# A change to a kernel

A Trainium2 kernel in raw Bass. Each change is traced through the code before it is run; then its result is given, and at the end why.

## The inputs

From the reference program:

~~~python
kernel_name = 'mk_sandwich_d1_jaxref_r8_fc14f4'
~~~

The reference program's inputs, by name, type and shape:

~~~text
L0_attn_hidden_states: float32 [2, 1024, 512]
L0_attn_w_in: float32 [1284, 512]
L0_attn_conv_w: float32 [768, 4]
L0_attn_conv_b: float32 [768]
L0_attn_A_log: float32 [4]
L0_attn_D: float32 [4]
L0_attn_dt_bias: float32 [4]
L0_attn_w_out: float32 [512, 512]
L0_attn_ln1_w: float32 [512]
L0_attn_ln2_w: float32 [512]
L0_attn_gate_w: float32 [1792, 512]
L0_attn_up_w: float32 [1792, 512]
L0_attn_down_w: float32 [512, 1792]
L0_ffn_W_res: float32 [16, 512]
L0_ffn_W_pre: float32 [4, 512]
L0_ffn_W_post: float32 [4, 512]
L0_ffn_H_res_base: float32 [4, 4]
L0_ffn_H_pre_base: float32 [4]
L0_ffn_H_post_base: float32 [4]
L0_ffn_gate: float32 [1]
L0_ffn_W_branch: float32 [128, 128]
~~~

## The kernel

This version passes the check below. Parts that the changes do not touch are left out, as marked.

~~~python
from contextlib import ExitStack
import concourse.bass as bass
from concourse import mybir
F32 = mybir.dt.float32
F32R = mybir.dt.float32r
ACT = mybir.ActivationFunctionType
ALU = mybir.AluOpType
AX = mybir.AxisListType
P = 128
D = 512
KD = D // P
H = 4
INTER = 1792
NJ = INTER // P
TOK = 2048
BATCHES = 2
TA = 256
CA = TA // P
NA = TOK // TA
TB = 512
CB = TB // P
NB = TOK // TB
NXBC = 6
TAPS = 4
HALO = TAPS - 1
NPAIR = 5
# ... lines 27 to 30 left out
MASKED = -1.0e30
SHIFT = 80.0
# ... lines 33 to 39 stand in the diff
        return ap[m]
    names = " ".join("bcde"[:len(ap.shape) - 2])
    return ap[bass.ds(m, 1)].rearrange(f"a p {names} -> (a p) {names}") if len(ap.shape) == 3 else \
        ap[bass.ds(m, 1)].squeeze(0)
class Steps:
    def __init__(self, eng, sem, per_tile):
        self.eng, self.sem, self.per_tile, self.k, self.m = eng, sem, per_tile, 0, 0
# ... lines 47 to 57 left out
def mamba_mlp_mhc(nc, x, w_in, w_dt, conv_w, conv_b, w_out, gate_w, up_w, down_w, ln_w,
                  rows, w_logit, w_branch, out):
    DT = 18
    h_scr = nc.dram_tensor("h_scr", (NA, P, CA, D), F32, kind="Internal").ap()
    h2t_scr = nc.dram_tensor("h2t_scr", (NA, P, KD, TA), F32, kind="Internal").ap()
    x_a = x.rearrange("(m t p) d -> m p t d", t=CA, p=P)
# ... lines 64 to 67 left out
    with ExitStack() as whole:
        def sem(name):
# ... lines 70 to 75 stand in the diff
        ln_sb = sb(whole, "ln_sb", [P, 2 * KD])
        halfc = sb(whole, "halfc", [P, CB])
        idle = sb(whole, "idle", [P, 1])
        epsc = sb(whole, "epsc", [P, CB])
# ... lines 80 to 95 stand in the diff
            wout_sb = sb(st, "wout_sb", [P, H, D])
            convw_sb = sb(st, "convw_sb", [P, NXBC, TAPS])
            convb_sb = sb(st, "convb_sb", [P, NXBC])
            a_rate = sb(st, "a_rate", [P, 2 * H])
            x_t = sb(st, "x_t", [P, 2, CA, D])
            h0 = sb(st, "h0", [P, 2, CA, D])
            u = sb(st, "u", [P, CA, D])
            u_hi = sb(st, "u_hi", [P, KD, TA], F32R)
            u_lo = sb(st, "u_lo", [P, KD, TA], F32R)
            xraw = sb(st, "xraw", [P, NXBC, HALO + TA])
            xbc = sb(st, "xbc", [P, 2, NXBC, TA])
            xbc_tanh = sb(st, "xbc_tanh", [P, NXBC * TA])
            z_tanh = sb(st, "z_tanh", [P, 2, 2 * TA])
            zs = sb(st, "zs", [P, 2, H, TA])
# ... lines 110 to 119 left out
            h2t = sb(st, "h2t", [P, KD, TA])
# ... lines 121 to 139 left out
            wk = sb(st, "wk", [P, H])
            b_tp, b_ip = banks[0:2], banks[2:4]
# ... lines 142 to 148 stand in the diff
            su_g = sem("setup_gpsimd_steps")
            su_a = sem("setup_scalar_steps")
            x_in = [sem("x_loaded_even"), sem("x_loaded_odd")]
# ... lines 152 to 191 left out
            rms_step = sem("h_rms_steps")
            h2_ready = sem("h2_ready")
# ... lines 194 to 223 stand in the diff
                    def store(m):
                        sp.wait_ge(h2_ready, m * CA + CA)
                        sp.dma_start(at_tile(h_scr, m), h[:, :, :]).then_inc(a_out, 16)
                        sp.wait_ge(h2t_ready, m * 2 + 2)
                        sp.dma_start(at_tile(h2t_scr, m), h2t[:, :, :]).then_inc(a_out, 16)
                    with sp.Fori(0, NA // 2 - 1) as b:
# ... lines 230 to 235 left out
                    sp.wait_ge(a_out, 32 * NA)
                @block.gpsimd
                def _(pool):
                    g = nc.gpsimd
                    n = 0
                    def after(ins):
                        nonlocal n
                        n += 1
                        ins.then_inc(su_g, 1)
                        pool.wait_ge(su_g, n)
# ... lines 246 to 311 left out
                    def h_rms(m):
                        pool.wait_ge(ss_ready, m * CA + CA)
                        pool.wait_ge(h2_ready, m * CA)
                        g.tensor_tensor(msq[:, :], ss[:, :], epsc[:, 0:CA], ALU.add)\
# ... lines 316 to 324 stand in the diff
                            x_weighted(m, c)
                        h_rms(m)
                    ln_scales(0)
                    ln_scales(1)
                    with pool.Fori(0, NA // 2 - 1) as b:
                        for q in range(2):
                            m = b * 2 + q
                            scan(m, q, True)
                            ln_scales(m + 2)
                    scan(NA - 2, 0, True)
                    scan(NA - 1, 1, False)
# ... lines 336 to 342 stand in the diff
                        for i in range(2):
                            act.wait_ge(ut_done, m * 2 + i + 1)
                            act.wait_ge(dtp_done, m) if not isinstance(m, int) or m > 0 else None
                            a.copy(u_hi[:, 2 * i:2 * i + 2, :],
                                   b_tp[i][:, :].rearrange("p (k q) -> p k q", k=2)).then_inc(uh_ready, 1)
                    def conv_in(m, g):
                        act.wait_ge(ip_done, m * NPAIR + g + 1)
                        act.wait_ge(halo_ready, m + 1)
                        a.copy(xraw[:, 2 * g:2 * g + 2, HALO:HALO + TA],
                               b_ip[(QOF[0] + g) % 2][:, :].rearrange("p (k q) -> p k q", k=2))\
                            .then_inc(xraw_ready, 1)
                    def z_th(m, q, i):
                        act.wait_ge(ip_done, m * NPAIR + 3 + i + 1)
                        act.wait_ge(zs_ready, m * 2 + i - 1) if not (isinstance(m, int) and m == 0 and i < 1 + 1) else None
                        a.activation(z_tanh[:, i, :], b_ip[(q + 3 + i) % 2][:, :], ACT.Tanh, scale=0.5)\
                            .then_inc(ztanh, 1)
                    def dt_e(m):
                        act.wait_ge(dt_step, m * DT + 2)
                        a.activation(e1[:, :], nabs[:, :], ACT.Exp).then_inc(dt_exp, 1)
# ... lines 362 to 367 left out
                    def tok_major(m, c):
# ... lines 369 to 371 left out
                        a.copy(xb_tok[:, :], b_misc[:, 0:2 * P + H]).then_inc(xb_ready, 1)
                    def exp_cs(m, c):
# ... lines 374 to 377 left out
                        a.activation(ecs[:, :], b_cs[:, :], ACT.Exp).then_inc(ecs_ready, 1)
                    def decays(m, c):
                        act.wait_ge(diff_done, m * CA + c + 1)
                        a.activation(wt[:, :], wt[:, :], ACT.Exp).then_inc(e_ready, 1)
                        a.activation(decay[:, :], decay[:, :], ACT.Exp).then_inc(e_ready, 1)
                    def square_sum(m, c):
                        act.wait_ge(h_ready, m * CA + c + 1)
                        if not (isinstance(m, int) and m == 0):
                            act.wait_ge(h2t_done, m * 2)
                            act.wait_ge(rms_step, m * 2)
                        a.activation(h2[:, c, :], h[:, c, :], ACT.Square, scale=float(D) ** -0.5,
                                     accum_out=ss[:, c:c + 1])\
                            .then_inc(ss_ready, 1)
                    def h2t_copy(m):
                        for i in range(2):
# ... lines 393 to 417 stand in the diff
                            conv_in(m, g)
                        for i in range(2):
# ... lines 420 to 424 left out
                    def body(m, q, nxt):
                        QOF[0] = 1 - q
                        if nxt:
# ... lines 428 to 431 left out
                        if nxt:
# ... lines 433 to 435 left out
                        tok_major(m, 1)
                        exp_cs(m, 1)
# ... lines 438 to 443 stand in the diff
                            dt_e(m + 1)
                            xbc_th(m + 1, 1 - q)
# ... lines 446 to 450 left out
                    body(NA - 2, 0, True)
                    body(NA - 1, 1, False)
# ... lines 453 to 473 stand in the diff
                            v.bn_stats(st6[:, t, :], x_t[:, q, t, :]).then_inc(stats, 1)
                        dve.wait_ge(stats, m * CA + CA)
# ... lines 476 to 478 left out
                    def normalize(m, q):
                        dve.wait_ge(scales, m * 7 + 7)
                        if not (isinstance(m, int) and m == 0):
                            dve.wait_ge(ut_done, m * 2)
                        for t in range(CA):
                            v.tensor_scalar(h0[:, q, t, :], x_t[:, q, t, :], mom[:, t, 0:1], rstd[:, t:t + 1],
                                            ALU.subtract, ALU.mult).then_inc(h0_ready, 1)
                        for t in range(CA):
                            v.tensor_scalar(u[:, t, :], x_t[:, q, t, :], mom[:, t, 0:1], rr[:, t:t + 1],
                                            ALU.subtract, ALU.mult).then_inc(u_ready, 1)
                    def u_low(m):
                        for i in range(2):
                            dve.wait_ge(uh_ready, m * 2 + i + 1)
                            v.tensor_tensor(u_lo[:, 2 * i:2 * i + 2, :],
                                            b_tp[i][:, :].rearrange("p (k q) -> p k q", k=2),
                                            u_hi[:, 2 * i:2 * i + 2, :].bitcast(F32), ALU.subtract)\
                                .then_inc(ul_ready, 1)
                    def conv(m, q, g):
# ... lines 497 to 501 left out
                        for tap in range(TAPS - 1, -1, -1):
                            for ch in (2 * g, 2 * g + 1):
                                src = xraw[:, ch, tap:tap + TA]
# ... lines 505 to 552 left out
                    def differences(m, c):
# ... lines 554 to 561 left out
                        v.tensor_tensor(wt[:, :], heads(b_cs[:, :])[:, :, P - 1], xb_tok[:, 2 * P:2 * P + H],
                                        ALU.subtract).then_inc(diff_done, 1)
                    def decay_scores(m, q, c):
# ... lines 565 to 571 left out
                        for hh in range(H):
                            ins = v.scalar_tensor_tensor(decay[:, hh * P:hh * P + P], b_g[:, hh * P:hh * P + P],
# ... lines 574 to 576 left out
                    def y_gate(m, q, c):
# ... lines 578 to 580 left out
                        for hh in range(H):
                            ins = v.scalar_tensor_tensor(y[:, hh * P:hh * P + P], xbc[:, q, 0, c * P:c * P + P],
# ... lines 583 to 588 left out
                    def state_update(m, q, c):
# ... lines 590 to 592 left out
                        for hh in range(H):
                            ins = v.scalar_tensor_tensor(state[:, hh * P:hh * P + P], state[:, hh * P:hh * P + P],
                                                         ecs[:, hh * P + P - 1:hh * P + P],
                                                         b_cs[:, hh * P:hh * P + P], ALU.mult, ALU.add)
                        if last:
                            ins.then_inc(state_raw, 1)
                            dve.wait_ge(state_raw, (m + 1) // 2 if isinstance(m, int) else QH[0] + 1)
                            ins = v.tensor_scalar(state[:, :], state[:, :], keep[:, bass.ds(m + 1, 1)], None,
                                                  ALU.mult)
                        ins.then_inc(s_upd, 1)
                    def residual(m, q, c):
                        dve.wait_ge(o_done, m * CA + c + 1)
                        if not (isinstance(m, int) and m == 0):
# ... lines 606 to 610 left out
                            v.tensor_scalar(h2[:, t, :], h[:, t, :], rh[:, t:t + 1], None, ALU.mult)\
                                .then_inc(h2_ready, 1)
# ... lines 613 to 642 stand in the diff
                    z_silu(0, 0, 0)
# ... lines 644 to 646 left out
                    def body(m, q, nxt, nxt2):
                        if nxt:
                            u_low(m + 1)
                        differences(m, 0)
                        decay_scores(m, q, 0)
                        if nxt:
# ... lines 653 to 655 left out
                        if nxt:
# ... lines 657 to 682 left out
                def _(pe):
                    t_ = nc.tensor
                    def u_transpose(m):
                        pe.wait_ge(u_ready, m * CA + CA)
                        if not (isinstance(m, int) and m == 0):
                            pe.wait_ge(ul_ready, m * 2)
                            if not (isinstance(m, int) and m == 1):
                                pe.wait_ge(h2t_ready, (m - 1) * 2)
# ... lines 691 to 758 left out
                    def out_proj(m, c):
                        pe.wait_ge(yg_ready, m * CA + c + 1)
                        for hh in range(H):
                            ins = t_.matmul(b_g[:, :], y[:, hh * P:hh * P + P], wout_sb[:, hh, :],
                                            start=(hh == 0), stop=(hh == H - 1))
                        ins.then_inc(o_done, 1)
                    def h2_transpose(m):
                        pe.wait_ge(h2_ready, m * CA + CA)
                        for i in range(2):
                            for k in range(2):
                                for t in range(CA):
                                    ins = t_.transpose(b_tp[i][:, k * TA + t * P:k * TA + t * P + P],
                                                       h2[:, t, (2 * i + k) * P:(2 * i + k + 1) * P], ident[:, :])
# ... lines 772 to 781 stand in the diff
                            u_transpose(m + 1)
                        scan_in(m, q, 0)
                        if nxt:
# ... lines 785 to 787 left out
                        if nxt:
# ... lines 789 to 791 left out
                        if nxt:
                            in_proj(m + 1, 1 - q, 3)
                        scan_out(m, 1)
                        if nxt:
# ... lines 796 to 802 left out
                    body(NA - 2, 0, True)
# ... lines 804 to 810 stand in the diff
            h2_lo = sb(st, "h2_lo", [P, KD, TB], F32R)
# ... lines 812 to 815 left out
            glu = sb(st, "glu", [P, 2, TB])
# ... lines 817 to 823 stand in the diff
            eye = sb(st, "eye", [P, 4, 2, 4])
# ... lines 825 to 843 left out
            b_gate, b_up = banks[0], banks[1]
# ... lines 845 to 851 stand in the diff
            h2_in = sem("h2t_loaded")
            hm_in = sem("h_loaded")
            xb_in = sem("x_again_loaded")
            hh_ready = sem("h2_hi_ready")
            hl_ready = sem("h2_lo_ready")
# ... lines 857 to 889 left out
            with nc.Block() as block:
                @block.sync
                def _(sp):
                    def load_h2(m):
                        if not (isinstance(m, int) and m == 0):
                            sp.wait_ge(hl_ready, m * KD)
                        for uu in range(2):
                            sp.dma_start(h2_raw[:, :, uu * TA:uu * TA + TA],
                                         at_tile(h2t_scr_b[:, uu], m)).then_inc(h2_in, 16)
                    def load_hm(m):
                        if not (isinstance(m, int) and m == 0):
                            sp.wait_ge(x1_ready, m * CB)
                        for uu in range(2):
                            sp.dma_start(hm[:, 2 * uu:2 * uu + 2, :], at_tile(h_scr_b[:, uu], m))\
                                .then_inc(hm_in, 16)
                    def load_x(m):
                        if not (isinstance(m, int) and m == 0):
                            sp.wait_ge(fin, m * CB)
                        sp.dma_start(x1[:, :, :], at_tile(x_b, m)).then_inc(xb_in, 16)
                    def store(m):
# ... lines 910 to 923 stand in the diff
                    with sp.Fori(1, NB - 1) as m:
# ... lines 925 to 932 left out
                    sp.wait_ge(b_out, 16 * TOK // P)
                @block.gpsimd
                def _(pool):
# ... lines 936 to 990 left out
                    def final_add(m, t):
                        pool.wait_ge(fin_n, m * CB + t + 1)
                        g.tensor_tensor(mix[:, t, :], mix[:, t, :], x1[:, t, :], ALU.add)\
                            .then_inc(fin, 1)
                    def mhc(m):
# ... lines 996 to 1004 left out
                    with pool.Fori(0, NB) as m:
                        mhc(m)
# ... lines 1007 to 1023 stand in the diff
                        for k in range(KD):
                            a.copy(h2_hi[:, k, :], h2_raw[:, k, :]).then_inc(hh_ready, 1)
                    def gate_silu(m, j):
                        act.wait_ge(gate_done, m * NJ + j + 1)
                        if not (isinstance(m, int) and m * NJ + j == 0):
                            act.wait_ge(glu_ready, m * NJ + j)
                        a.activation(th[:, :], b_gate[:, :], ACT.Silu).then_inc(th_ready, 1)
                    def tr_copy(m, t):
                        i = m * CB + t
                        act.wait_ge(xt_done, i + 1)
                        if not (isinstance(m, int) and i == 0):
                            act.wait_ge(lg_done, i)
                        a.copy(tr[:, :], b_tr[:, :]).then_inc(xt_ready, 1)
                    def softmax_exp(m):
                        act.wait_ge(sm_in, m + 1)
                        a.activation(sm[:, :, :], sm[:, :, :], ACT.Exp).then_inc(sm_exp, 1)
                    def sink_exp(m):
                        act.wait_ge(z_in, m * 2 + 2)
                        a.activation(ze[:, :, :, :], zl[:, :, :, :], ACT.Exp).then_inc(z_exp, 1)
                        act.wait_ge(z_in, m * 2 + 2)
                        a.activation(pm[:, :, :, :], pm[:, :, :, :], ACT.Exp).then_inc(z_exp, 1)
                    def xpre_copy(m, t):
# ... lines 1046 to 1051 left out
                        a.copy(tr[:, 0:P], b_lg[:, 0:P]).then_inc(xpt_ready, 1)
                    def branch_share(m, t):
                        i = m * CB + t
                        act.wait_ge(br_done, i + 1)
                        for ii in range(4):
                            ins = a.activation(mix[:, t, ii * P:ii * P + P], b_lg[:, P:2 * P], ACT.Copy,
                                               scale=sm[:, t, 4 + ii:5 + ii])
                        ins.then_inc(ym_ready, 1)
                    def mix_norm(m, t):
                        i = m * CB + t
                        act.wait_ge(lnf, i * 4 + 4)
                        a.activation(mix[:, t, :], mix[:, t, :], ACT.Identity, bias=fs[:, t:t + 1],
                                     scale=fr[:, t:t + 1]).then_inc(fin_n, 1)
                    def body(m, mlp, mhc, c):
                        for j in range(NJ):
# ... lines 1067 to 1072 stand in the diff
                                if j == 2:
                                    tr_copy(c, 2)
# ... lines 1075 to 1080 left out
                        if mlp:
                            h2_high(m + 1) if not isinstance(m, int) or m < NB - 1 else None
                        if mhc:
# ... lines 1084 to 1089 left out
                    body(0, False, True, NB - 1)
                @block.vector
# ... lines 1092 to 1111 stand in the diff
                        n += 1
                        ins.then_inc(b_su, 1)
                        dve.wait_ge(b_su, n)
                    dve.wait_ge(b_su, 1)
                    after(v.tensor_scalar(sg[:, 1:2], sg[:, 0:1], 1.0, None, ALU.add))
                    after(v.reciprocal(sg[:, 2:3], sg[:, 1:2]))
                    after(v.tensor_scalar(sg[:, 3:4], sg[:, 2:3], -1.0, 1.0, ALU.mult, ALU.add))
                    after(v.memset(eye[:, :, :, :], 0.0))
                    for i in range(4):
                        after(v.tensor_scalar(eye[:, i, :, i], eye[:, i, :, i], sg[:, 3:4], None, ALU.add))
                    def h2_low(m):
                        for k in range(KD):
                            dve.wait_ge(hh_ready, m * KD + k + 1)
                            v.tensor_tensor(h2_lo[:, k, :], h2_raw[:, k, :], h2_hi[:, k, :].bitcast(F32),
                                            ALU.subtract).then_inc(hl_ready, 1)
# ... lines 1127 to 1134 left out
                    def mlp_out(m):
                        dve.wait_ge(down_done, m * NJ + NJ)
# ... lines 1137 to 1145 left out
                    def norm_out(m):
# ... lines 1147 to 1154 left out
                        for t in range(CB):
                            v.tensor_scalar(hm[:, t, :], hm[:, t, :], bm[:, t, 0:1], br[:, t:t + 1],
                                            ALU.subtract, ALU.mult).then_inc(nb_ready, 1)
                    def streams(m):
# ... lines 1159 to 1166 left out
                        for t in range(CB):
                            v.tensor_scalar(xn[:, t, :], x1[:, t, :], bm[:, t, 0:1], br[:, t:t + 1],
                                            ALU.subtract, ALU.mult).then_inc(xn_ready, 1)
                    def logits(m):
# ... lines 1171 to 1180 left out
                        v.tensor_tensor(sm4, pp, mx.broadcast_to([P, CB, 2, 4]), ALU.subtract).then_inc(sm_in, 1)
# ... lines 1182 to 1189 left out
                        for c in range(2):
                            v.scalar_tensor_tensor(flat_i(pm, c), flat_i(zl, c), SHIFT, col_b(c),
                                                   ALU.add, ALU.subtract).then_inc(z_in, 1)
# ... lines 1193 to 1237 left out
                    def x_pre(m):
                        if not (isinstance(m, int) and m == 0):
                            dve.wait_ge(b_out, m * 16 * CB)
                        for t0 in range(0, CB, 2):
                            for n4 in range(4):
                                for t in (t0, t0 + 1):
                                    src, wgt = xn[:, t, n4 * P:n4 * P + P], sm[:, t, n4:n4 + 1]
# ... lines 1245 to 1248 left out
                                    ins = v.scalar_tensor_tensor(mix[:, t, 0:P], src, wgt, mix[:, t, 0:P],
# ... lines 1250 to 1254 left out
                    def mix_stats(m, t):
                        step(v.bn_stats(f6[:, t, :], mix[:, t, :]), wait=False)
# ... lines 1257 to 1281 left out
                    def body(m, mlp, mhc, c):
                        if mhc:
                            dve.sem_clear(c_step)
                            s.begin(0)
# ... lines 1286 to 1291 stand in the diff
                                if j == 0:
                                    streams(c)
# ... lines 1294 to 1325 left out
                def _(pe):
                    t_ = nc.tensor
                    def product(m, j, bank, w_hi, w_lo, signal, fresh=False, midway=None):
                        n = 0
                        for k in range(KD):
                            if k == KD // 2 and midway:
                                midway()
                            if fresh:
                                pe.wait_ge(hl_ready, m * KD + k + 1)
# ... lines 1335 to 1339 left out
                    def gate(m, j, midway=None):
                        i = m * NJ + j
                        if not (isinstance(m, int) and i == 0):
                            pe.wait_ge(th_ready, i)
                        product(m, j, b_gate, gate_hi, gate_lo, gate_done, j == 0, midway)
                    def up(m, j, first, midway=None):
                        i = m * NJ + j
                        if first:
                            pe.wait_ge(up_l, j + 1)
                        if not (isinstance(m, int) and i == 0):
                            pe.wait_ge(glu_ready, i)
                        product(m, j, b_up, up_hi, up_lo, up_done, midway=midway)
                    def down(m, j):
# ... lines 1353 to 1362 stand in the diff
                        ins.then_inc(down_done, 1)
                    def stream_transpose(c, t):
                        i = c * CB + t
                        pe.wait_ge(xn_ready, i + 1)
                        if not (isinstance(c, int) and i == 0):
# ... lines 1368 to 1370 left out
                        ins.then_inc(xt_done, 1)
                    def stream_logits(c, t):
# ... lines 1373 to 1378 stand in the diff
                                            wlog[:, k, :], start=(k == 0), stop=(k == KD - 1))
                        ins.then_inc(lg_done, 1)
                    def branch_transpose(c, t):
# ... lines 1382 to 1385 left out
                        t_.transpose(b_lg[:, 0:P], mix[:, t, 0:P], ident[:, :]).then_inc(xpt_done, 1)
# ... lines 1387 to 1390 left out
                    def body(m, mlp, mhc, c, first):
# ... lines 1392 to 1421 left out
def kernel(**inputs):
# ... lines 1423 to 1429 left out
    w_in = i["L0_attn_w_in"].T
# ... lines 1431 to 1452 left out
    for name, a in feeds.items():
        a = _np.ascontiguousarray(a)
        arrays[f"in_{name}"] = a
        args.append(nc.dram_tensor(f"in_{name}", a.shape, _mybir.dt.from_np(a.dtype), kind="ExternalInput").ap())
    args.append(nc.dram_tensor("out_0", (TOK, D), F32, kind="ExternalOutput").ap())
# ... lines 1458 to 1460 left out
~~~

## The check

Each version is built for the chip and then run in the instruction-level simulator with its race detector on. The run must end, and the outputs must be finite and agree with the reference within bounds. A version can fail by a data race, a semaphore race, a deadlock, NaN or inf, wrong values, a read of memory that it has not written, or a refusal by the build. The simulator fills memory that was never written with NaN and refuses most reads of bytes that still belong to an earlier tile. The race detector takes semaphore waits and drains, with what follows from them, as order. Queue order serves between TensorE's matmuls and transposes, except in the row-tile case below; on another engine it does not order a compute instruction's write after an earlier compute instruction's read, whatever the distance. It also counts as data races, when nothing orders them, two engines on one PSUM bank and 32-partition quadrant, reads included; two matmuls from different row tiles of one tiling mode into one bank and quadrant; and two Pool instructions in which different Q7 cores both read or both write the same 16 partitions, the cores being counted from each operand's start partition. A wait on an engine's compute instruction covers its earlier compute instructions. Most reads of SBUF or PSUM bytes last written under another tensor's name are refused, padding included.

## Change 1, to the kernel above

~~~diff
--- before.py
+++ after.py
@@ -33,7 +33,7 @@
 SCALE_UP = 5.5406223843935098e34
 LN1P_TERMS = 8
 SU_G = 15
-SU_V = 4
+SU_V = 5
 CSTEPS = 2 * CB + (2 * CB + 7) + 3 + 6 + 6 * (2 * SINK - 1) + 3 * CB + 16 * (CB - 1) + CB
 def at_tile(ap, m):
     if isinstance(m, int):
@@ -70,6 +70,10 @@
             return whole.enter_context(nc.semaphore(name))
         def sb(stack, name, shape, dt=F32):
             return stack.enter_context(nc.sbuf_tensor(name, shape, dt))
+        def over_raw(stack, name, shape):
+            with nc.sbuf_tensor(f"{name}_raw", shape, F32) as raw:
+                pass
+            return sb(stack, f"{name}_lo", shape, F32R), raw
         ident = sb(whole, "ident", [P, P])
         rows_sb = sb(whole, "rows_sb", [P, 64])
         NR = rows.shape[1]
@@ -80,16 +84,15 @@
         epsm = sb(whole, "epsm", [P, CB])
         zeroc = sb(whole, "zeroc", [P, 1])
         gate_hi = sb(whole, "gate_hi", [P, NJ, KD * P], F32R)
-        gate_lo = sb(whole, "gate_lo", [P, NJ, KD * P], F32R)
+        gate_lo, gate_raw = over_raw(whole, "gate", [P, NJ, KD * P])
         banks = [whole.enter_context(nc.psum_tensor(f"bank{i}", [P, 512], F32)) for i in range(8)]
         with ExitStack() as st:
             tri = sb(st, "tri", [P, P])
             negmask = sb(st, "negmask", [P, P])
             ones = sb(st, "ones", [P, P])
             keep = sb(st, "keep", [P, NA + 1])
-            w_raw = sb(st, "w_raw", [P, 2, 4 * P])
             win_hi = sb(st, "win_hi", [P, KD, 2 * NPAIR * P], F32R)
-            win_lo = sb(st, "win_lo", [P, KD, 2 * NPAIR * P], F32R)
+            win_lo, win_raw = over_raw(st, "win", [P, KD, 2 * NPAIR * P])
             wdt_raw = sb(st, "wdt_raw", [P, KD, H])
             wdt_hi = sb(st, "wdt_hi", [P, KD, H], F32R)
             wdt_lo = sb(st, "wdt_lo", [P, KD, H], F32R)
@@ -142,7 +145,11 @@
             b_cs, b_g, b_y, b_misc = banks[4], banks[5], banks[6], banks[7]
             DT0 = 264
             c_in = sem("constants_loaded")
-            wraw_in = [sem("raw_weight_loaded_0"), sem("raw_weight_loaded_1")]
+            ln_in = sem("norm_weights_loaded")
+            win_in = [sem(f"w_in_chunk{k}_loaded") for k in range(KD)]
+            gate_in = sem("gate_weights_loaded")
+            ghi = sem("gate_hi_ready")
+            glo = sem("gate_lo_ready")
             whi = sem("weight_hi_ready")
             wlo = sem("weight_lo_ready")
             su_v = sem("setup_vector_steps")
@@ -194,30 +201,20 @@
             h2t_done = sem("h2_transposed")
             h2t_ready = sem("h2t_copied")
             a_out = sem("block_a_stored")
-            PIN = 2 * NPAIR * P // 512 * KD + (KD if (2 * NPAIR * P) % 512 else 0)
-            pieces = []
-            for k in range(KD):
-                for c0 in range(0, 2 * NPAIR * P, 512):
-                    pieces.append(("in", k, c0, min(512, 2 * NPAIR * P - c0)))
-            for j in range(NJ):
-                pieces.append(("gate", j, 0, KD * P))
-            assert len(pieces) - NJ == PIN
             with nc.Block() as block:
                 @block.sync
                 def _(sp):
-                    sp.dma_start(ln_sb[:, :], ln_w).then_inc(c_in, 16)
+                    sp.dma_start(ln_sb[:, :], ln_w).then_inc(ln_in, 16)
+                    sp.dma_start(x_t[:, 0, :, :], x_a[0]).then_inc(x_in[0], 16)
+                    for k in range(KD):
+                        sp.dma_start(win_raw[:, k, :], w_in[:, k, :]).then_inc(win_in[k], 16)
                     sp.dma_start(rows_sb[:, 0:NR], rows.broadcast_to([P, NR])).then_inc(c_in, 16)
                     sp.dma_start(convw_sb[:, :, :], conv_w).then_inc(c_in, 16)
                     sp.dma_start(convb_sb[:, :], conv_b).then_inc(c_in, 16)
                     sp.dma_start(wdt_raw[:, :, :], w_dt).then_inc(c_in, 16)
+                    sp.dma_start(x_t[:, 1, :, :], x_a[1]).then_inc(x_in[1], 16)
                     sp.dma_start(wout_sb[:, :, :], w_out).then_inc(c_in, 16)
-                    for m in range(2):
-                        sp.dma_start(x_t[:, m, :, :], x_a[m]).then_inc(x_in[m], 16)
-                    for n, (kind, a, c0, w) in enumerate(pieces):
-                        if n >= 2:
-                            sp.wait_ge(wlo, n - 1)
-                        src = w_in[:, a, c0:c0 + w] if kind == "in" else gate_w[:, a, :]
-                        sp.dma_start(w_raw[:, n % 2, 0:w], src).then_inc(wraw_in[n % 2], 16)
+                    sp.dma_start(gate_raw[:, :, :], gate_w).then_inc(gate_in, 16)
                     def load_x(m, q):
                         sp.wait_ge(u_ready, (m - 2) * CA + CA)
                         sp.dma_start(x_t[:, q, :, :], at_tile(x_a, m)).then_inc(x_in[q], 16)
@@ -316,9 +313,15 @@
                             .then_inc(rms_step, 1)
                         pool.wait_ge(rms_step, m * 2 + 1)
                         g.tensor_tensor(rh[:, :], msq[:, :], halfc[:, 0:CA], ALU.pow).then_inc(rms_step, 1)
+                    def gate_low(m):
+                        pool.wait_ge(ghi, m + 1)
+                        two = slice(2 * m, 2 * m + 2) if isinstance(m, int) else bass.ds(m * 2, 2)
+                        g.tensor_tensor(gate_lo[:, two, :], gate_raw[:, two, :],
+                                        gate_hi[:, two, :].bitcast(F32), ALU.subtract).then_inc(glo, 1)
                     def scan(m, q, nxt):
                         if nxt:
                             halo(m + 1)
+                            gate_low(m)
                         for c in range(CA):
                             a_tri(m, q, c)
                             c_decayed(m, q, c)
@@ -336,7 +339,16 @@
                 @block.scalar
                 def _(act):
                     a = nc.scalar
-                    act.wait_ge(c_in, 96)
+                    act.wait_ge(ln_in, 16)
+                    for k in range(KD):
+                        act.wait_ge(win_in[k], 16)
+                        a.activation(win_hi[:, k, :], win_raw[:, k, :], ACT.Copy,
+                                     scale=ln_sb[:, k:k + 1]).then_inc(whi, 1)
+                    act.wait_ge(c_in, 80)
+                    for k in range(KD):
+                        ins = a.activation(wdt_hi[:, k, :], wdt_raw[:, k, :], ACT.Copy,
+                                           scale=ln_sb[:, k:k + 1])
+                    ins.then_inc(su_a, 1)
                     a.activation(a_rate[:, 0:H], rows_sb[:, 0:H], ACT.Exp).then_inc(su_a, 1)
                     a.activation(a_rate[:, H:2 * H], rows_sb[:, 0:H], ACT.Exp).then_inc(su_a, 1)
                     def u_high(m):
@@ -393,25 +405,15 @@
                             act.wait_ge(h2t_done, m * 2 + i + 1)
                             if not (isinstance(m, int) and m == 0):
                                 act.wait_ge(a_out, m * 32)
-                            a.copy(h2t[:, 2 * i:2 * i + 2, :],
-                                   b_tp[i][:, :].rearrange("p (k q) -> p k q", k=2)).then_inc(h2t_ready, 1)
+                            for k in range(2):
+                                ins = a.activation(h2t[:, 2 * i + k, :], b_tp[i][:, k * TA:k * TA + TA],
+                                                   ACT.Copy, scale=ln_sb[:, KD + 2 * i + k:KD + 2 * i + k + 1])
+                            ins.then_inc(h2t_ready, 1)
                     QOF = [0]
-                    for n_, (kind, r, c0, w) in enumerate(pieces):
-                        act.wait_ge(wraw_in[n_ % 2], 16 * (n_ // 2 + 1))
-                        if kind == "in":
-                            a.activation(win_hi[:, r, c0:c0 + w], w_raw[:, n_ % 2, 0:w], ACT.Copy,
-                                         scale=ln_sb[:, r:r + 1]).then_inc(whi, 1)
-                        else:
-                            for k in range(KD):
-                                ins = a.activation(gate_hi[:, r, k * P:k * P + P],
-                                                   w_raw[:, n_ % 2, k * P:k * P + P], ACT.Copy,
-                                                   scale=ln_sb[:, KD + k:KD + k + 1])
-                            ins.then_inc(whi, 1)
-                        if n_ == PIN - 1:
-                            for k in range(KD):
-                                ins = a.activation(wdt_hi[:, k, :], wdt_raw[:, k, :], ACT.Copy,
-                                                   scale=ln_sb[:, k:k + 1])
-                            ins.then_inc(su_a, 1)
+                    def gate_high(m):
+                        act.wait_ge(gate_in, 16)
+                        two = slice(2 * m, 2 * m + 2) if isinstance(m, int) else bass.ds(m * 2, 2)
+                        a.copy(gate_hi[:, two, :], gate_raw[:, two, :]).then_inc(ghi, 1)
                     def front(m, q):
                         QOF[0] = q
                         for g in range(3):
@@ -438,6 +440,8 @@
                         if nxt:
                             z_th(m + 1, 1 - q, 0)
                         decays(m, 1)
+                        if nxt:
+                            gate_high(m)
                         square_sum(m, 0)
                         if nxt:
                             z_th(m + 1, 1 - q, 1)
@@ -453,21 +457,12 @@
                 @block.vector
                 def _(dve):
                     v = nc.vector
-                    dve.wait_ge(c_in, 96)
-                    dve.wait_ge(su_a, 2)
                     n = 0
                     def after(ins):
                         nonlocal n
                         n += 1
                         ins.then_inc(su_v, 1)
                         dve.wait_ge(su_v, n)
-                    after(v.tensor_scalar(a_rate[:, :], a_rate[:, :], -1.0, None, ALU.mult))
-                    after(v.tensor_scalar(convw_sb[:, :, :].rearrange("p c t -> p (c t)"),
-                                          convw_sb[:, :, :].rearrange("p c t -> p (c t)"), 0.5, None, ALU.mult))
-                    after(v.tensor_scalar(convb_sb[:, :], convb_sb[:, :], 0.5, None, ALU.mult))
-                    after(v.tensor_scalar(wout_sb[:, :, :].rearrange("p h d -> p (h d)"),
-                                          wout_sb[:, :, :].rearrange("p h d -> p (h d)"), 0.5, None, ALU.mult))
-                    assert n == SU_V
                     def ln_stats(m, q):
                         dve.wait_ge(x_in[q], (m - q) * 8 + 16)
                         for t in range(CA):
@@ -613,30 +608,28 @@
                     QH = [0]
                     ln_stats(0, 0)
                     normalize(0, 0)
-                    for n_, (kind, r, c0, w) in enumerate(pieces):
-                        dve.wait_ge(whi, n_ + 1)
-                        raw = w_raw[:, n_ % 2, :]
-                        if kind == "in":
-                            v.scalar_tensor_tensor(win_lo[:, r, c0:c0 + w], raw[:, 0:w], ln_sb[:, r:r + 1],
-                                                   win_hi[:, r, c0:c0 + w].bitcast(F32),
-                                                   ALU.mult, ALU.subtract).then_inc(wlo, 1)
-                        else:
-                            for k in range(KD):
-                                ins = v.scalar_tensor_tensor(gate_lo[:, r, k * P:k * P + P],
-                                                             raw[:, k * P:k * P + P],
-                                                             ln_sb[:, KD + k:KD + k + 1],
-                                                             gate_hi[:, r, k * P:k * P + P].bitcast(F32),
-                                                             ALU.mult, ALU.subtract)
-                            ins.then_inc(wlo, 1)
-                        if n_ == PIN - 1:
-                            dve.wait_ge(su_a, 3)
-                            for k in range(KD):
-                                ins = v.scalar_tensor_tensor(wdt_lo[:, k, :], wdt_raw[:, k, :],
-                                                             ln_sb[:, k:k + 1], wdt_hi[:, k, :].bitcast(F32),
-                                                             ALU.mult, ALU.subtract)
-                            ins.then_inc(su_v, 1)
+                    dve.wait_ge(ln_in, 16)
+                    for k in range(KD):
+                        dve.wait_ge(whi, k + 1)
+                        v.scalar_tensor_tensor(win_lo[:, k, :], win_raw[:, k, :], ln_sb[:, k:k + 1],
+                                               win_hi[:, k, :].bitcast(F32),
+                                               ALU.mult, ALU.subtract).then_inc(wlo, 1)
+                    u_low(0)
+                    dve.wait_ge(su_a, 1)
+                    for k in range(KD):
+                        ins = v.scalar_tensor_tensor(wdt_lo[:, k, :], wdt_raw[:, k, :], ln_sb[:, k:k + 1],
+                                                     wdt_hi[:, k, :].bitcast(F32), ALU.mult, ALU.subtract)
+                    after(ins)
+                    dve.wait_ge(c_in, 80)
+                    dve.wait_ge(su_a, 3)
+                    after(v.tensor_scalar(a_rate[:, :], a_rate[:, :], -1.0, None, ALU.mult))
+                    after(v.tensor_scalar(convw_sb[:, :, :].rearrange("p c t -> p (c t)"),
+                                          convw_sb[:, :, :].rearrange("p c t -> p (c t)"), 0.5, None, ALU.mult))
+                    after(v.tensor_scalar(convb_sb[:, :], convb_sb[:, :], 0.5, None, ALU.mult))
+                    after(v.tensor_scalar(wout_sb[:, :, :].rearrange("p h d -> p (h d)"),
+                                          wout_sb[:, :, :].rearrange("p h d -> p (h d)"), 0.5, None, ALU.mult))
+                    assert n == SU_V
                     ln_stats(1, 1)
-                    u_low(0)
                     normalize(1, 1)
                     for g in range(3):
                         conv(0, 0, g)
@@ -772,10 +765,10 @@
                             ins.then_inc(h2t_done, 1)
                     pe.wait_ge(su_g, SU_G)
                     u_transpose(0)
-                    pe.wait_ge(wlo, PIN)
-                    pe.wait_ge(su_v, SU_V + 1)
+                    pe.wait_ge(wlo, KD)
                     for g in range(NPAIR):
                         in_proj(0, 0, g)
+                    pe.wait_ge(su_v, SU_V)
                     dt_proj(0)
                     def body(m, q, nxt):
                         if nxt:
@@ -804,7 +797,7 @@
                     body(NA - 1, 1, False)
         with ExitStack() as st:
             up_hi = sb(st, "up_hi", [P, NJ, KD * P], F32R)
-            up_lo = sb(st, "up_lo", [P, NJ, KD * P], F32R)
+            up_lo, up_raw = over_raw(st, "up", [P, NJ, KD * P])
             down_sb = sb(st, "down_sb", [P, NJ, D])
             h2_raw = sb(st, "h2_raw", [P, KD, TB])
             h2_hi = sb(st, "h2_hi", [P, KD, TB], F32R)
@@ -817,7 +810,6 @@
             tr = sb(st, "tr", [P, D])
             prod = tr
             mix = sb(st, "mix", [P, CB, D])
-            up_raw = mix
             wlog = sb(st, "wlog", [P, KD, NLOG])
             wbr = sb(st, "wbr", [P, P])
             sg = sb(st, "sg", [P, 4])
@@ -845,7 +837,10 @@
             b_down = banks[2:6]
             b_tr, b_lg = banks[6], banks[7]
             k_in = sem("b_constants_loaded")
-            ur_in = [sem("up_raw_loaded_0"), sem("up_raw_loaded_1")]
+            UP_LOADS = [(0, 1), (1, 2), (2, 4), (4, 8), (8, NJ)]
+            DOWN_LOADS = [(0, 2), (2, NJ)]
+            ur_in = [sem(f"up_load{i}_done") for i in range(len(UP_LOADS))]
+            dn_in = [sem(f"down_load{i}_done") for i in range(len(DOWN_LOADS))]
             up_h = sem("up_hi_ready")
             up_l = sem("up_lo_ready")
             b_su = sem("b_setup_steps")
@@ -910,14 +905,21 @@
                         for t in range(CB):
                             sp.wait_ge(fin, m * CB + t + 1)
                             sp.dma_start(at_tile(out_b[:, :, t], m), mix[:, t, :]).then_inc(b_out, 16)
+                    def load_up(i):
+                        j0, j1 = UP_LOADS[i]
+                        sp.dma_start(up_raw[:, j0:j1, :], up_w[:, j0:j1, :]).then_inc(ur_in[i], 16)
+                    def load_down(i):
+                        j0, j1 = DOWN_LOADS[i]
+                        sp.dma_start(down_sb[:, j0:j1, :], down_w[:, j0:j1, :]).then_inc(dn_in[i], 16)
                     load_h2(0)
+                    for i in range(3):
+                        load_up(i)
+                    load_down(0)
+                    load_up(3)
+                    load_down(1)
+                    load_up(4)
                     sp.dma_start(wlog[:, :, :], w_logit).then_inc(k_in, 16)
                     sp.dma_start(wbr[:, :], w_branch).then_inc(k_in, 16)
-                    for j in range(NJ):
-                        if j >= 2:
-                            sp.wait_ge(up_l, j - 1)
-                        sp.dma_start(up_raw[:, j % 2, :], up_w[:, j, :]).then_inc(ur_in[j % 2], 16)
-                        sp.dma_start(down_sb[:, j, :], down_w[:, j, :]).then_inc(k_in, 16)
                     load_hm(0)
                     load_x(0)
                     load_h2(1)
@@ -1007,17 +1009,17 @@
                 @block.scalar
                 def _(act):
                     a = nc.scalar
-                    for j in range(NJ):
-                        act.wait_ge(ur_in[j % 2], 16 * (j // 2 + 1))
-                        for k in range(KD):
-                            ins = a.activation(up_hi[:, j, k * P:k * P + P], up_raw[:, j % 2, k * P:k * P + P],
-                                               ACT.Copy, scale=ln_sb[:, KD + k:KD + k + 1])
-                        ins.then_inc(up_h, 1)
-                        if j == 0:
-                            a.activation(sg[:, 0:1], rows_sb[:, 16:17], ACT.Exp, scale=-1.0).then_inc(b_su, 1)
-                            act.wait_ge(h2_in, 32)
-                            for k in range(KD):
-                                a.copy(h2_hi[:, k, :], h2_raw[:, k, :]).then_inc(hh_ready, 1)
+                    def up_high(j):
+                        for i, (j0, j1) in enumerate(UP_LOADS):
+                            if j0 == j:
+                                act.wait_ge(ur_in[i], 16)
+                        a.copy(up_hi[:, j, :], up_raw[:, j, :]).then_inc(up_h, 1)
+                    a.activation(sg[:, 0:1], rows_sb[:, 16:17], ACT.Exp, scale=-1.0).then_inc(b_su, 1)
+                    act.wait_ge(h2_in, 32)
+                    for k in range(KD):
+                        a.copy(h2_hi[:, k, :], h2_raw[:, k, :]).then_inc(hh_ready, 1)
+                    up_high(0)
+                    up_high(1)
                     def h2_high(m):
                         act.wait_ge(h2_in, m * 32 + 32)
                         act.wait_ge(up_done, m * NJ)
@@ -1067,6 +1069,8 @@
                             if mhc and j == 2:
                                 tr_copy(c, 0)
                                 tr_copy(c, 1)
+                            if mlp and not mhc and j + 2 < NJ:
+                                up_high(j + 2)
                             if mlp:
                                 gate_silu(m, j)
                             if mhc:
@@ -1092,20 +1096,16 @@
                 def _(dve):
                     v = nc.vector
                     PER = CSTEPS
-                    for j in range(NJ):
+                    def up_low(j):
                         dve.wait_ge(up_h, j + 1)
-                        for k in range(KD):
-                            ins = v.scalar_tensor_tensor(up_lo[:, j, k * P:k * P + P],
-                                                         up_raw[:, j % 2, k * P:k * P + P],
-                                                         ln_sb[:, KD + k:KD + k + 1],
-                                                         up_hi[:, j, k * P:k * P + P].bitcast(F32),
-                                                         ALU.mult, ALU.subtract)
-                        ins.then_inc(up_l, 1)
-                        if j == 0:
-                            for k in range(KD):
-                                dve.wait_ge(hh_ready, k + 1)
-                                v.tensor_tensor(h2_lo[:, k, :], h2_raw[:, k, :], h2_hi[:, k, :].bitcast(F32),
-                                                ALU.subtract).then_inc(hl_ready, 1)
+                        v.tensor_tensor(up_lo[:, j, :], up_raw[:, j, :],
+                                        up_hi[:, j, :].bitcast(F32), ALU.subtract).then_inc(up_l, 1)
+                    for k in range(KD):
+                        dve.wait_ge(hh_ready, k + 1)
+                        v.tensor_tensor(h2_lo[:, k, :], h2_raw[:, k, :], h2_hi[:, k, :].bitcast(F32),
+                                        ALU.subtract).then_inc(hl_ready, 1)
+                    up_low(0)
+                    up_low(1)
                     n = 1
                     def after(ins):
                         nonlocal n
@@ -1286,6 +1286,8 @@
                         for j in range(NJ):
                             if mhc and j == 0:
                                 norm_out(c)
+                            if mlp and not mhc and j + 2 < NJ:
+                                up_low(j + 2)
                             if mlp:
                                 gate_up(m, j)
                             if mhc:
@@ -1353,10 +1355,12 @@
                         i = m * NJ + j
                         pe.wait_ge(glu_ready, i + 1)
                         if j == 0:
-                            if isinstance(m, int) and m == 0:
-                                pe.wait_ge(k_in, 16 * (2 + NJ))
-                            else:
+                            if not (isinstance(m, int) and m == 0):
                                 pe.wait_ge(mo_ready, m * CB)
+                        if isinstance(m, int) and m == 0:
+                            for i, (j0, j1) in enumerate(DOWN_LOADS):
+                                if j0 == j:
+                                    pe.wait_ge(dn_in[i], 16)
                         for t in range(CB):
                             ins = t_.matmul(b_down[t][:, :], glu[:, j % 2, t * P:t * P + P], down_sb[:, j, :],
                                             start=(j == 0), stop=(j == NJ - 1))
@@ -1373,6 +1377,8 @@
                         i = c * CB + t
                         if t == 0 and not (isinstance(c, int) and c == 0):
                             pe.wait_ge(ym_ready, i)
+                        if t == 0:
+                            pe.wait_ge(k_in, 32)
                         pe.wait_ge(xt_ready, i + 1)
                         for k in range(KD):
                             ins = t_.matmul(b_lg[:, t * NLOG:(t + 1) * NLOG], tr[:, k * P:k * P + P],
~~~

### Trace

1. Hunks in order.
- `SU_V` 4→5.
- New `over_raw` gives a `_lo` tensor and a `_raw` handle allocated and freed just before it. It is used for gate, win and up; `w_raw` is gone.
- Semaphores `ln_in`, `win_in[k]`, `gate_in`, `ghi`, `glo` replace `wraw_in`. The piece list is gone.
- Sync loads are reordered.
- Pool: `gate_low(m)` is added in `scan`.
- Scalar: `win_hi` and `wdt_hi` move first, `h2t_copy` now scales by the norm weight, and `gate_high(m)` is added in `body`.
- Vector: setup is reordered.
- PE: new waits on `wlo` and `su_v`.
- Block B: up/down loads in chunks, `up_high`/`up_low` interleaved, and `k_in` now counts 32.

2. Aliasing in `over_raw`. `raw` is opened and closed, and the `_lo` tensor with the same shape and a 4-byte dtype is opened next, so both start at the same address. Each raw byte is written by DMA under the raw name, read by ScalarE under it, then read by the subtracting instruction, which writes the same bytes under `_lo`. For win the order is `win_in[k]` ≥ 16, `whi` ≥ k+1, `wlo`. No read of raw is printed after the `_lo` write. The footprint shrinks by `w_raw`, 2×512×4 = 4096 B, so space is not in question.

3. Constants. `c_in` is now incremented by rows, convw, convb, wdt and wout: 5×16 = 80, matching `act.wait_ge(c_in, 80)` and the DVE wait. `ln_sb` is covered by `ln_in` ≥ 16 on both engines. Whether Pool setup waits on `c_in` with some number lies in left-out lines.

4. Vector steps. `after(ins)` for `wdt_lo` gives 1 and four more give 5; `assert n == SU_V` holds. `su_a` is raised at wdt_hi (1) and twice for a_rate (3); DVE waits for 1 and then 3. These agree.

5. Could setup stall? DVE runs `u_low(0)` early and needs `uh_ready` from ScalarE, which follows `ut_done` of `u_transpose(0)`, which needs `su_g` and `u_ready` = 2 from `normalize(0, 0)`. ScalarE's own setup before that waits only on DMAs. Those DMAs wait on nothing. `in_proj(0, ...)` waits `wlo` ≥ 4, which DVE supplies before `u_low(0)`. `dt_proj(0)` waits `su_v` ≥ 5, supplied after `su_a` ≥ 3. No cycle shows here.

6. Gate counts. `gate_high(m)` and `gate_low(m)` run for m = 0..6, two j each: 14 = `NJ`. The last pair is 12:14, in bounds. `ghi` reaches 7, and `gate_low(6)` waits for 7. The counts match; what remains is where each stands in its queue.

7. Is `ghi` produced before Pool's other duties are needed? Pool, first trip: `ln_scales(0)`, `ln_scales(1)`, `scan(0, 0, True)`. Inside: `halo(1)`, then `gate_low(0)` with `pool.wait_ge(ghi, 1)`, and only after it `a_tri(0,0,0)`, `c_decayed(0,0,0)`, `x_weighted(0,0)`, then chunk 1. No other printed call issues `a_tri` for tile 0.

8. ScalarE, first trip. The only `gate_high(0)` is in `body(0, 0, True)`, directly after `decays(m, 1)`. Its queue first passes `tok_major(0,1)`, `exp_cs(0,1)` and `decays(0,1)`, the last with `act.wait_ge(diff_done, m * CA + c + 1)` = 2. The queue stands at that wait until DVE has finished `differences(0, 0)` and `differences(0, 1)`.

9. What do those need? `differences` subtracts using `heads(b_cs[:, :])[:, :, P - 1]`, the per-head totals of the cumulative sum in bank 4, 4×128 columns wide. PE fills that bank in `scan_in`, whose operands and waits are in left-out lines. The name `a_tri` (rate times triangle, one per chunk on Pool) fits exactly the operand of that cumulative sum, and Pool has not issued it. That link is inferred, not printed.

10. A second path not resting on the name: `state_update(m, q, c)` also reads `b_cs[:, hh * P:hh * P + P]` as the state product, so bank 4 is used twice per chunk. Chunk 1's sums must therefore come after chunk 0's state product is consumed. That product is built from weighted x, and `x_weighted(0, 0)` is Pool work behind `gate_low(0)`. The y matmul similarly needs `c_decayed(0,0,0)`. Thus `diff_done` = 2 requires at least chunk 0 of Pool's `scan(0)`.

11. The ring: Pool stands at `ghi` ≥ 1; ScalarE stands before `gate_high(0)` for `diff_done`; DVE stands for `b_cs`; PE stands for Pool's `a_tri` or `x_weighted`. A queue issues its waits in order, so Pool cannot pass `gate_low(0)`. Nothing else increments `ghi`. This holds in the first trip on every schedule.

12. Norm weights elsewhere: gate and up are now unscaled while `h2t` is scaled by `ln_sb[:, KD + k]` for k = 0..3 on the hidden dimension's partition layout. The product is algebraically the same. ScalarE may read PSUM here, and `b_tp[i][:, k*TA:...]` matches the two-k layout.

13. Block B loads. Chunks (0,1),(1,2),(2,4),(4,8),(8,14) cover 14; `up_high(j)` waits when j is a chunk start. ScalarE issues `up_high(j+2)` before `gate_silu(m, j)`, DVE `up_low(j+2)` before `gate_up`, and PE's `up` waits `up_l` ≥ j+1, so two are always ahead. `down` waits `dn_in[0]` at j=0 and `dn_in[1]` at j=2. The first `h2_high` waits `h2_in` ≥ 32, two loads of 16. `k_in` ≥ 32 matches wlog and wbr. `up_raw` no longer lies in `mix`. These are sound as printed.

14. Weighing. Accesses in steps 2, 12 and 13 close. The ring in step 11 is met during the first tile of block A, before any output, and does not depend on timing. Its one unseen link (what `scan_in` reads) has two independent supports. The forecast is that the run stops with Pool at `ghi` and ScalarE at `diff_done`.

Verdict before the run: it deadlocks (chance of passing: 4 in 100).

### Result

The version deadlocked.

~~~text
DeadlockException: Deadlock detected!
simulate(): machine quiescent with 13 timeline(s) still parked — deadlock:
  Core 0: ACT waits for PE, PE waits for PL, PL waits for ACT.
  The program has branches, so an instruction said to be still to come may never run.
  Core 0: ACT is stuck at I-510 (EventSemaphore, just before kernel.py:390): cumsum_done (Sem138) is 0 and must be >= 1. PE I-1984 (Matmult, kernel.py:732) would add 1, but PE is stuck at it; 7 more instructions would add to it.
  Core 0: PE is stuck at I-1984 (Matmult, kernel.py:732): atri_ready (Sem135) is 0 and must be >= 1. PL I-227 (TensorTensor, kernel.py:293) would add 1, but comes 4 instructions after I-9169, where PL is stuck; 7 more instructions would add to it.
  Core 0: PL is stuck at I-9169 (FusedRegOps, just before kernel.py:319): gate_hi_ready (Sem107) is 0 and must be >= 1. ACT I-554 (TensorCopy, kernel.py:416) would add 1, but comes 24 instructions after I-510, where ACT is stuck; 2 more instructions would add to it.
  Core 0: SP is stuck at I-9163 (FusedRegOps, just before kernel.py:223): h2_ready (Sem157) is 0 and must be >= 2. DVE I-1242 (TensorScalarPtr, kernel.py:606) would add 1, but comes 148 instructions after I-975, where DVE is stuck; 7 more instructions would add to it.
  Core 0: DVE is stuck at I-975 (EventSemaphore, just before kernel.py:554): exp_cumsum_ready (Sem139) is 0 and must be >= 1. ACT I-511 (Activation, kernel.py:390) would add
~~~

## Trying a fix

Step 11 found this ring. PL is parked on gate_hi_ready 0 (needs 1), PE at 732 on atri_ready 0, ACT at 390 on cumsum_done 0, with `gate_high` 24 instructions further on. `gate_low(m)` must follow the chunk work that ACT needs first.

~~~diff
--- before.py
+++ after.py
@@ -322,9 +322,10 @@
                         if nxt:
                             halo(m + 1)
-                            gate_low(m)
                         for c in range(CA):
                             a_tri(m, q, c)
                             c_decayed(m, q, c)
                             x_weighted(m, c)
+                        if nxt:
+                            gate_low(m)
                         h_rms(m)
                     ln_scales(0)
~~~

Pool now issues both chunks before waiting for `ghi`. ScalarE issues `gate_high(m)` before `square_sum(m, 0)`, and `h_rms(m)` already needs that sum, so the moved wait adds no dependence on later ScalarE work. The count stays seven pairs, and space is unchanged. The remaining risk is a fault in block B or in the shared `_raw` and `_lo` bytes that the early stop hid; the printed waits there agree. Chance of passing: 88 in 100.

The patched version passed the check.

The run confirms that the ring is gone and that block B, which the early stop had hidden, passes too; the patched version was not run on a chip. The patch cures the fault and keeps all of the change. `h_rms(m)` stood behind the gate subtraction before the patch too; now that subtraction is directly ahead of it. This adds no new cross-engine condition for `h_rms(m)`: its wait for `ss_ready` already implied `gate_high(m)`. The message's waits refine step 11: ScalarE stood at `cumsum_done`, not `diff_done`.

## Why change 1 failed

The deciding rule comes from the code and the message: each engine's queue passes its waits in order, so work behind a wait cannot supply what that wait needs. Before the change the gate weights were split in setup by ScalarE and DVE, and Pool's `scan` had no wait on that split. A chip would be harmed (not run): the Trainium skill's page on debugging hangs names an unsatisfiable set of semaphore waits as a cause of hangs, and this ring depends on no timing.

The trace in hindsight. Steps 7 and 8 decided it: Pool's wait on `ghi` ahead of `a_tri`, and `gate_high(0)` late in ScalarE's queue. Steps 8, 11 and 14 are false on the standing places. Step 8's "The queue stands at that wait" and step 11's "ScalarE stands before `gate_high(0)` for `diff_done`" put ScalarE too far along: it never passed the earlier `cumsum_done` wait. Step 14's forecast repeats that. Step 11's "DVE stands for `b_cs`" should be `exp_cumsum_ready`, outside the ring. Step 13 is false in "The first `h2_high` waits `h2_in` ≥ 32": 32 is the setup wait, and `h2_high(1)` waits for 64; "two are always ahead" fails at the end, where `j + 2 < NJ` stops it. Steps 9 and 10 rested on left-out lines and a name; `atri_ready` settles the link in step 9, while step 10's path was not tested.

To carry over. When a change puts a cross-engine wait into a queue, find the increment that it needs in the other engine's queue and list every wait ahead of that increment; if one of them needs, directly or through further engines, work queued behind the new wait, the kernel deadlocks there.
